# Wavelet attention block followed by a shared expert and routed experts

A Trainium2 kernel in raw Bass, and a series of changes to it. Each change is traced through the code, then its result is given.

For an input of 2 × 1024 tokens `NT` is 16 and `LAST` is 3, and the shared expert runs over four token groups with `SHT` = 2 hidden tiles each. For each group PE's `shared_up` fills `bank[0]` to `bank[3]`, ACT turns them into `sgate` and `sh_up`, Pool multiplies these into `sh_hid`, PE's `shared_down` writes `bank[4]`, ACT's `keep_down` copies it to `sh_down`, and Pool's `shared_add` adds it to `x1`. For the routed experts, vector and PE build the row tables, Pool gathers rows into a ring of `GBUF` = 6 buffers, PE transposes and multiplies them, and `down` accumulates expert `e` in `bank[3 + e % 2]`. Each engine follows its own queue, and counting semaphores such as `s_shupe`, `s_shhid`, `s_shout`, `s_shdn` and `s_base` order the engines against each other.

## The inputs

The reference program's inputs, by name, type and shape:

~~~text
L0_attn_x: float32 [2, 1024, 128]
L0_attn_h_filter: float32 [4, 128]
L0_attn_g_filter: float32 [4, 128]
L0_attn_h_synth: float32 [4, 128]
L0_attn_g_synth: float32 [4, 128]
L0_attn_norm_gamma: float32 [128]
L0_attn_norm_beta: float32 [128]
L0_ffn_gate_w: float32 [16, 128]
L0_ffn_up_w: float32 [16, 512, 128]
L0_ffn_up_b: float32 [16, 512]
L0_ffn_gw: float32 [16, 512, 128]
L0_ffn_gb: float32 [16, 512]
L0_ffn_down_w: float32 [16, 128, 512]
L0_ffn_down_b: float32 [16, 128]
L0_ffn_sh_gate_w: float32 [256, 128]
L0_ffn_sh_up_w: float32 [256, 128]
L0_ffn_sh_down_w: float32 [128, 256]
~~~

## The kernel

This version passes the check below. Parts that the changes do not touch are left out, as marked.

~~~python
from contextlib import ExitStack
import concourse.bass as bass
from concourse import mybir
ALU = mybir.AluOpType
ACT = mybir.ActivationFunctionType
AX = mybir.AxisListType
F32 = mybir.dt.float32
F16 = mybir.dt.float16
BF16 = mybir.dt.bfloat16
I32 = mybir.dt.int32
U32 = mybir.dt.uint32
U16 = mybir.dt.uint16
P = 128
LN_EPS = 1e-5
ATTN_EPS = 1e-6
HEAD = 8
def wavelet_attention_moe(nc, x, packed, weights, shared, down_b, out):
    NB, SEQ, C = x.shape
    TOK = NB * SEQ
    E, _, KINDS, FT, _ = weights.shape
    SHT = shared.shape[1] // KINDS
    CAP = -(-TOK * 2 // E)
    BLK = TOK // 256
    BPB = BLK // NB
    NT = TOK // P
    N1, N2 = SEQ // 2, SEQ // 4
    ROW = C + E
    GBUF = 6
    CH = CAP // P
    BITS = 30
    LOW = 14
    HI = 16
    h_rows = nc.dram_tensor("h_rows", [TOK, ROW], F32)
    ctx = ExitStack()
    with ctx:
        ctx.enter_context(nc.allow_low_precision(reason="exact integers"))
        def sb(name, shape, dt=F32):
            return ctx.enter_context(nc.sbuf_tensor(name, shape, dt))
        def sem(name):
            return ctx.enter_context(nc.semaphore(name))
        bank = [ctx.enter_context(nc.psum_tensor(f"bank{i}", [P, 512], F32)) for i in range(8)]
# ... lines 42 to 68 left out
        def carve(n, base=None):
            if base is not None:
                at[0] = base
            a = area[:, at[0]:at[0] + n]
            at[0] += n
            return a
# ... lines 75 to 102 left out
        SGB = 1024 // CAP
        sgate_e = sgate[:, :, :].rearrange("p t n -> p (t n)").rearrange("p (s n) -> p s n", n=CAP)
        UP_BANKS = [bank[i] for i in (0, 1, 2, 6, 7)]
        def up_bank(q):
            return UP_BANKS[q % len(UP_BANKS)]
# ... lines 108 to 179 left out
        s_shdn = sem("s_shdn")
        s_shupe = sem("s_shupe")
        s_shsil = sem("s_shsil")
        s_shhid = sem("s_shhid")
# ... lines 184 to 211 left out
        PHASE = ((1, 0), (0, 1), (1, 1), (0, 2))
        TAPS = (((0, 0), (1, 1), (2, 2)), ((3, 1), (4, 2)))
        def tap_sum(f, k):
            return (taps[:, 8 + 4 * f:9 + 4 * f], comb[:, f, 2:3], taps[:, 11 + 4 * f:12 + 4 * f],
                    comb[:, f, 0:1], comb[:, f, 1:2])[k]
        NORMS = [("x", 0), ("x", 1), ("t", 0), ("t", 1), ("x1", 0), ("t", 2), ("x1", 1), ("t", 3), ("x1", 2), ("x1", 3)]
        def norm_no(kind, g):
            return NORMS.index((kind, g)) + 1
        def norm_tiles_of(n):
            kind, g = NORMS[n - 1]
            return tiles(g) if kind == "x" else group(g)
        LAST = NT // 4 - 1
        def group(g):
            return slice(4 * g, 4 * g + 4)
        def psum_t(i):
            return bank[i // 4][:, (i % 4) * P:(i % 4 + 1) * P]
        def tiles(b):
            return slice(b * NT // NB, (b + 1) * NT // NB)
        ROUNDS = [b for b in range(BITS - LOW - 2, -1, -2)] + [b for b in range(LOW - 2, -1, -2)]
        PERIOD = 5
# ... lines 232 to 234 left out
            def load_x(b):
                sp.dma_start(x_tok[:, tiles(b), :].rearrange("p (k r) c -> p k (r c)", r=2),
                             x_v[:, b * BPB:(b + 1) * BPB, :]).then_inc(s_x[b], 16)
# ... lines 238 to 251 left out
                         down_b.rearrange("e c -> (e c)").partition_broadcast(P)).then_inc(s_db_in, 16)
            for n in range(NT // 4):
                sp.wait_ge(s_base, n + 1)
                sp.dma_start(out_v[:, 2 * n:2 * n + 2, :],
                             x1[:, 4 * n:4 * n + 4, :].rearrange("p (k r) c -> p k (r c)", r=2)).then_inc(s_store, 16)
            sp.wait_ge(s_hstore, 16 * NB)
            sp.wait_ge(s_store, 16 * (NT // 4))
            sp.wait_ge(s_scat, 16 * CH * E)
        @block.gpsimd
        def _(pool):
            step = [0]
            def link(ins):
                step[0] += 1
                ins.then_inc(s_pool, 1)
                pool.wait_ge(s_pool, step[0])
            link(pool.memset(ident[:, :], 0.0))
            pool.affine_select(out=ident[:, :], in_=ident[:, :], compare_op=ALU.not_equal, fill=1.0, base=0,
                               pattern=[[-1, P]], channel_multiplier=1).then_inc(s_ident, 1)
            pool.memset(half_pow[:, :], -0.5)
            pool.memset(xp[:, :, :, 0:1], 0.0)
            pool.memset(xp[:, :, :, N1 + 1:N1 + 2], 0.0)
            pool.memset(l1p[:, :, 0:1], 0.0)
            pool.memset(l1p[:, :, N1 + 1:N1 + 4], 0.0)
            for band, n in ((h1p, N1), (r1p, N1), (h2p, N2), (ap_, N2)):
                pool.memset(band[:, :, 0:1], 0.0)
                last = pool.memset(band[:, :, n + 1:n + 2], 0.0)
            last.then_inc(s_pad, 1)
            link(pool.memset(same8[:, :], 1.0))
            link(pool.affine_select(out=same8[:, :], in_=same8[:, :], compare_op=ALU.is_ge, fill=0.0, base=0,
                                    pattern=[[-8, 16], [0, 8]], channel_multiplier=1))
            link(pool.affine_select(out=same8[:, :], in_=same8[:, :], compare_op=ALU.is_ge, fill=0.0, base=7,
                                    pattern=[[8, 16], [0, 8]], channel_multiplier=-1))
            pool.tensor_copy(same8_bf[:, :], same8[:, :])
            pool.affine_select(out=earlier[:, :], in_=same8[:, :], compare_op=ALU.is_ge, fill=0.0, base=-1,
                               pattern=[[1, P]], channel_multiplier=-1)
            link(pool.memset(sel_lo[:, :], 1.0))
            link(pool.affine_select(out=sel_lo[:, :], in_=sel_lo[:, :], compare_op=ALU.is_ge, fill=0.0, base=0,
                                    pattern=[[1, P]], channel_multiplier=-8))
            link(pool.affine_select(out=sel_lo[:, :], in_=sel_lo[:, :], compare_op=ALU.is_ge, fill=0.0, base=7,
                                    pattern=[[-1, P]], channel_multiplier=8))
            pool.iota(token_no[:, :], pattern=[[1, 2], [256, BLK], [0, E]], base=0, channel_multiplier=2,
                      allow_small_or_imprecise_dtypes=True).then_inc(s_masks, 1)
            def norm_scale(n):
                w = norm_tiles_of(n)
                pool.wait_ge(s_stats, n)
                pool.tensor_tensor(rstd[:, w], var_eps[:, w], half_pow[:, w], ALU.pow).then_inc(s_rstd, 1)
            norm_scale(1)
            norm_scale(2)
            pool.wait_ge(s_const, 16)
            pool.wait_ge(s_xp, 4)
            acc, part = h1p[:, 1, 1:N1 + 1], sgate[:, 0, :]
            for k, (r, o) in enumerate(PHASE):
                dst = part if k else acc
                link(pool.tensor_tensor(dst, xp[:, r, 1, o:o + N1], taps[:, 4 + k:5 + k].to_broadcast([P, N1]), ALU.mult))
                if k:
                    ins = pool.tensor_tensor(acc, acc, part, ALU.add)
                    if k < 3:
                        link(ins)
            ins.then_inc(s_h1p, 1)
            pool.wait_ge(s_xnv, NB)
            pool.wait_ge(s_xna, NB)
            pool.tensor_tensor(x_tok[:, :, :], x_tok[:, :, :],
                               beta_bc.unsqueeze(1).to_broadcast([P, NT, C]), ALU.add).then_inc(s_xb, 1)
            for n in range(3, len(NORMS) + 1):
                norm_scale(n)
            def shared_add(n):
                pool.wait_ge(s_shdn, n + 1)
                x1_n = x1[:, group(n), :].rearrange("p i c -> p (i c)")
                pool.tensor_tensor(x1_n, sh_down[:, :], x1_n, ALU.add).then_inc(s_base, 1)
            pool.wait_ge(s_hna, LAST + 1)
            pool.wait_ge(s_hnv, 1)
            for n in range(LAST + 1):
                for t in range(SHT):
                    pool.wait_ge(s_shsil, SHT * n + t + 1)
                    pool.wait_ge(s_shupe, SHT * n + t + 1)
                    if n >= 2:
                        pool.wait_ge(s_shout, n - 1)
                    pool.tensor_tensor(sh_hid[:, n % 2, t, :], sh_up[:, t, :], sgate[:, t, :], ALU.mult).then_inc(s_shhid, 1)
                if n:
                    shared_add(n - 1)
            def gather(e):
                g, k = divmod(e, 8)
                if e % 8 == 0:
                    pool.wait_ge(s_rows, g + 1)
                if e >= GBUF:
                    pool.wait_ge(s_eo, CH * (e - GBUF + 1))
                for c in range(CH):
                    pool.indirect_dma_start(out=gath[:, e % GBUF, c, :], out_offset=None, in_=h_rows[:, :],
                                            in_offset=bass.IndirectOffsetOnAxis(ap=rows[:, g, c, k:k + 1], axis=0),
                                            ).then_inc(s_gath[e % GBUF], 16)
            def scatter(e):
                g, k = divmod(e, 8)
                if e == 0:
                    pool.wait_ge(s_store, 16 * (NT // 4))
                else:
                    pool.wait_ge(s_scat, 16 * CH * e)
                for c in range(CH):
                    pool.wait_ge(s_eo, CH * e + c + 1)
                    pool.indirect_dma_start(out=out_rows, in_=eo[:, e % 2, c, :], in_offset=None,
                                            out_offset=bass.IndirectOffsetOnAxis(ap=rows[:, g, c, k:k + 1], axis=0),
                                            compute_op=ALU.add).then_inc(s_scat, 16)
            pool.wait_ge(s_hstore, 16 * NB)
            for e in range(GBUF - 1):
                gather(e)
                if e == 3:
                    shared_add(LAST)
            for e in range(E):
                if e + GBUF - 1 < E:
                    gather(e + GBUF - 1)
                scatter(e)
        def weigh(act, e):
            act.wait_ge(s_eb, e + 1)
            for c in range(CH):
                act.activation(eo[:, e % 2, c, :], eo[:, e % 2, c, :], ACT.Copy,
                               scale=gath[:, e % GBUF, c, C + e:C + e + 1]).then_inc(s_eo, 1)
        @block.scalar
        def _(act):
            def diagonals(first, scales):
                for k, scale in enumerate(scales):
                    last = act.activation(diag[:, first + k, :], ident[:, :], ACT.Copy, scale=scale)
                last.then_inc(s_diag, 1)
            def norm_tiles(those, dst, src):
                for i in those:
                    last = act.activation(dst(i), src(i), ACT.Identity, bias=shift[:, i:i + 1],
                                          scale=rstd[:, i:i + 1])
                return last
            def norm_x(b):
                act.wait_ge(s_shift, b + 1)
                norm_tiles(range(8 * b + 1, 8 * b + 8, 2), lambda i: xn_tok[:, i, :],
                           lambda i: x_tok[:, i, :]).then_inc(s_xna, 1)
            def keep_xp(b, r):
                act.wait_ge(s_xnT, 2 * b + r + 1)
                act.copy(xp[:, r, b, 1:N1 + 1], bank[2 * b + r][:, :]).then_inc(s_xp, 1)
            act.wait_ge(s_ident, 1)
            act.wait_ge(s_const, 16)
            diagonals(0, [taps[:, 4 + k:5 + k] for k in range(4)])
            norm_x(0)
            act.wait_ge(s_pad, 1)
            keep_xp(0, 0)
            keep_xp(0, 1)
            norm_x(1)
            keep_xp(1, 0)
            keep_xp(1, 1)
            act.wait_ge(s_comb, 1)
            diagonals(9, [tap_sum(1, k) for k in range(5)])
            diagonals(4, [tap_sum(0, k) for k in range(5)])
            act.wait_ge(s_h1, 1)
            act.copy(h1p[:, 0, 1:N1 + 1], bank[4][:, :]).then_inc(s_h1a, 1)
            act.wait_ge(s_l2, 1)
            act.activation(expf[:, :], l2f[:, :], ACT.Exp).then_inc(s_exp, 1)
            act.wait_ge(s_qvT, 1)
            act.copy(vT[:, :], bank[6][:, :]).then_inc(s_vT, 1)
            act.wait_ge(s_qvT, 2)
            act.copy(kT[:, :], bank[7][:, :]).then_inc(s_kT, 1)
            act.wait_ge(s_attnT, 2)
            act.copy(ap_[:, 1, 1:N2 + 1], bank[7][:, 0:N2]).then_inc(s_apa, 1)
            for b in range(NB):
                act.wait_ge(s_up2, b + 1)
                act.copy(r1p[:, b, 2:N1 + 2:2], bank[5 + b][:, 0:N2]).then_inc(s_r1a, 1)
            def normalise_sum(g):
                act.wait_ge(s_shift, norm_no("t", g))
                norm_tiles(range(4 * g, 4 * g + 4), lambda i: x1[:, i, :], psum_t).then_inc(s_aff, 1)
            def features(g):
                act.wait_ge(s_shift, norm_no("x1", g))
                norm_tiles(range(4 * g, 4 * g + (2 if g == LAST else 4)), lambda i: hrow[:, i, 0:C],
                           lambda i: x1[:, i, :]).then_inc(s_hna, 1)
            def keep_hT(g):
                act.wait_ge(s_hTp, g + 1)
                act.copy(hT[:, group(g), :].rearrange("p i t -> p (i t)"), bank[6 + g % 2][:, :]).then_inc(s_hT, 1)
            normalise_sum(0)
            normalise_sum(1)
            for g in range(LAST + 1):
                if g + 2 <= LAST:
                    normalise_sum(g + 2)
                features(g)
                if g:
                    keep_hT(g - 1)
            keep_hT(LAST)
            act.wait_ge(s_logit, 1)
            act.activation(sel[:, 0, :], bank[4][:, 0:256], ACT.Sigmoid).then_inc(s_score, 1)
            act.wait_ge(s_score, 1)
            act.copy(hrow[:, :, C:ROW].rearrange("p (k r) e -> p k r e", r=2),
                     sel[:, 0, :].rearrange("p (r e k) -> p k r e", r=2, e=E)).then_inc(s_hrow, 1)
            def keep_down(n):
                act.wait_ge(s_shout, n + 1)
                if n:
                    act.wait_ge(s_base, n)
                act.copy(sh_down[:, :], bank[4][:, :]).then_inc(s_shdn, 1)
            for n in range(LAST + 1):
                for t in range(SHT):
                    if n:
                        act.wait_ge(s_shhid, SHT * (n - 1) + t + 1)
                    act.wait_ge(s_shg, SHT * n + t + 1)
                    act.activation(sgate[:, t, :], bank[t][:, :], ACT.Silu).then_inc(s_shsil, 1)
                    act.wait_ge(s_shu, SHT * n + t + 1)
                    act.copy(sh_up[:, t, :], bank[2 + t][:, :]).then_inc(s_shupe, 1)
                if n:
                    keep_down(n - 1)
            keep_down(LAST)
            for q in range(E * FT):
                e, j = divmod(q, FT)
                act.wait_ge(s_gu, q + 1)
                if q >= SGB:
                    act.wait_ge(s_hid, q - SGB + 1)
                act.activation(sgate_e[:, q % SGB, :], up_bank(q)[:, CAP:2 * CAP], ACT.Silu,
                               bias=biasT[:, 1, j, e:e + 1]).then_inc(s_sil, 1)
                if j == 2 and e > 0:
                    weigh(act, e - 1)
            weigh(act, E - 1)
        @block.vector
        def _(dve):
            step = [0]
            def link(ins):
                step[0] += 1
                ins.then_inc(s_dve, 1)
                dve.wait_ge(s_dve, step[0])
            def row_stats(n, src):
                w = norm_tiles_of(n)
                for i in range(w.start, w.stop):
                    last = dve.bn_stats(stats[:, i, :], src(i))
                link(last)
                for i in range(w.start, w.stop):
                    last = dve.bn_aggr(mean_var[:, i, :], stats[:, i, :])
                link(last)
                dve.tensor_scalar(var_eps[:, w], mean_var[:, w, 1], LN_EPS, None, ALU.add).then_inc(s_stats, 1)
            def norm_shift(n):
                w = norm_tiles_of(n)
                dve.wait_ge(s_rstd, n)
                dve.scalar_tensor_tensor(shift[:, w], mean_var[:, w, 0], -1.0, rstd[:, w], ALU.mult, ALU.mult).then_inc(s_shift, 1)
            def norm_tiles(those, dst, src):
                for i in those:
                    last = dve.tensor_scalar(dst(i), src(i), rstd[:, i:i + 1], shift[:, i:i + 1], ALU.mult, ALU.add)
                return last
# ... lines 485 to 513 left out
            def level2(dst, t0):
                link(dve.tensor_scalar(dst, l1p[:, :, 0:N1:2], taps[:, t0:t0 + 1], None, ALU.mult))
                for k in range(1, 4):
                    ins = dve.scalar_tensor_tensor(dst, l1p[:, :, k:k + N1:2], taps[:, t0 + k:t0 + k + 1], dst,
                                                   ALU.mult, ALU.add)
                    if k < 3:
                        link(ins)
                return ins
# ... lines 522 to 557 left out
            def x1_t(i):
                return x1[:, i, :]
            def stats_of_sum(g):
                dve.wait_ge(s_up1, g + 1)
                row_stats(norm_no("t", g), psum_t)
            def block_out(g):
                dve.wait_ge(s_aff, g + 1)
                link(dve.tensor_tensor(x1[:, group(g), :], x1[:, group(g), :],
                                       gamma_bc.unsqueeze(1).to_broadcast([P, 4, C]), ALU.mult))
                if g == 0:
                    dve.wait_ge(s_xb, 1)
                dve.tensor_tensor(x1[:, group(g), :], x1[:, group(g), :], x_tok[:, group(g), :], ALU.add).then_inc(s_x1b, 1)
            def stats_of_x1(g):
                dve.wait_ge(s_x1b, g + 1)
                row_stats(norm_no("x1", g), x1_t)
            stats_of_sum(0)
            norm_shift(norm_no("t", 0))
            for g in range(LAST + 1):
                if g < LAST:
                    stats_of_sum(g + 1)
                block_out(g)
                if g:
                    norm_shift(norm_no("x1", g - 1))
                if g < LAST:
                    norm_shift(norm_no("t", g + 1))
                stats_of_x1(g)
            norm_shift(norm_no("x1", LAST))
            dve.wait_ge(s_shift, len(NORMS))
            norm_tiles(range(4 * LAST + 2, 4 * LAST + 4), lambda i: hrow[:, i, 0:C], x1_t).then_inc(s_hnv, 1)
            dve.wait_ge(s_scT, 1)
            link(dve.tensor_copy(score2[:, :].rearrange("p (t r) -> p r t", r=2),
# ... lines 589 to 647 left out
            def one_hot(dst, k, g):
                part = slot_h[:, k, :].rearrange("p (n e) -> p n e", e=8)[:, g::2, :]
                for a in range(HI):
                    last = dve.tensor_scalar(dst[:, g::2, a, :], part, float(a), None, ALU.is_equal)
                return last
            def times_token(g):
                lo = one_lo[:, g::2, :, :]
                tok_g = token_no[:, :].rearrange("p (n e) -> p n e", e=8)[:, g::2, :]
                return dve.tensor_tensor(lo, lo, tok_g.unsqueeze(2).to_broadcast([P, NT, HI, 8]), ALU.mult)
            def own_expert(g):
                dve.wait_ge(s_tab, g + 1)
                link(dve.tensor_tensor(ext[:, 0:P].rearrange("p (b e) -> p b e", e=8),
                                       bank[6 + g][:, 0:P].rearrange("p (b e) -> p b e", e=8),
                                       pick[:, :].unsqueeze(1).to_broadcast([P, HI, 8]), ALU.mult))
                dve.tensor_reduce(itab[:, g * HI:(g + 1) * HI], ext[:, 0:P].rearrange("p (b e) -> p b e", e=8), AX.X,
                                  ALU.add).then_inc(s_itab, 1)
            def keep_table(g):
                dve.wait_ge(s_itT, g + 1)
                dve.tensor_copy(itabT[:, g * P:(g + 1) * P], bank[5][0:HI, 0:P]).then_inc(s_itTe, 1)
            def slot_rows(g):
                dve.wait_ge(s_spread, g + 1)
                link(dve.tensor_tensor(ext[:, P:2 * P].rearrange("p (g e a) -> p g e a", g=CH, e=8),
                                       bank[5][:, P:2 * P].rearrange("p (g a e) -> p g e a", g=CH, e=8),
                                       pick[:, :].unsqueeze(1).unsqueeze(1).to_broadcast([P, CH, 8, 8]), ALU.mult))
                dve.tensor_reduce(rows[:, g, :, :].rearrange("p c e -> p (c e)"),
                                  ext[:, P:2 * P].rearrange("p (m a) -> p m a", a=8), AX.X, ALU.add).then_inc(s_rows, 1)
# ... lines 674 to 685 left out
            def keep_x(e):
                dve.wait_ge(s_xsT, e + 1)
                if e >= 2:
                    dve.wait_ge(s_gu, FT * (e - 1))
                dve.tensor_copy(xselT[:, e % 2, :], bank[5][:, 0:CAP]).then_inc(s_xs, 1)
            def add_bias(e):
                dve.wait_ge(s_dn, e + 1)
                if e >= 2:
                    dve.wait_ge(s_scat, 16 * CH * (e - 1))
                dve.tensor_tensor(eo[:, e % 2, :, :], bank[3 + e % 2][:, 0:CAP].rearrange("p (c d) -> p c d", c=CH),
                                  down_b_bc[:, e, :].unsqueeze(1).to_broadcast([P, CH, C]), ALU.add).then_inc(s_eb, 1)
# ... lines 697 to 711 left out
        def _(pe):
            pe.wait_ge(s_ident, 1)
            def stay_warm(n, spare):
                for _ in range(n):
                    pe.matmul(spare[:, 0:P], ident[:, :], ident[:, :], start=True, stop=True)
            stay_warm(18, bank[7])
            for b in range(NB):
                for r in range(2):
# ... lines 720 to 726 left out
            for k, (r, o) in enumerate(PHASE):
                last = pe.matmul(bank[4][:, :], diag[:, k, :], xp[:, r, 0, o:o + N1], start=(k == 0), stop=(k == 3))
            last.then_inc(s_h1, 1)
            def place(n, t):
                blk, par = divmod(4 * n + t, 2)
                return blk // BPB, par, (blk % BPB) * P, bank[n][:, t * P:(t + 1) * P]
            def add_xn(n):
                pe.wait_ge(s_xp, 2 * (n // 2) + 2)
                for t in range(4):
                    b, par, m0, dst = place(n, t)
                    pe.matmul(dst, xp[:, par, b, m0 + 1:m0 + 1 + P], ident[:, :], start=(t == 0), stop=False,
                              skip_group_check=True)
            def synth(n, those, band, d0):
                for t in those:
                    b, par, m0, dst = place(n, t)
                    for k, o in TAPS[par]:
                        last = pe.matmul(dst, band[:, b, m0 + o:m0 + o + P], diag[:, d0 + k, :], start=False,
                                         stop=(d0 == 4 and o == 2), skip_group_check=True)
                return last
            def synth2_high(n, those=range(4)):
                if n // 2 == 0:
                    pe.wait_ge(s_h1a, 1)
                else:
                    pe.wait_ge(s_h1p, 1)
                pe.wait_ge(s_diag, 2)
                synth(n, those, h1p, 9)
            def synth2_low(n):
                pe.wait_ge(s_diag, 3)
                pe.wait_ge(s_r1v, n // 2 + 1)
                pe.wait_ge(s_r1a, n // 2 + 1)
                synth(n, range(4), r1p, 4).then_inc(s_up1, 1)
            add_xn(0)
            add_xn(1)
            synth2_high(0)
            pe.wait_ge(s_l2, 1)
            for k in range(4):
                last = pe.transpose(bank[6][:, k * P:(k + 1) * P], l2f[:, k * P:(k + 1) * P], ident[:, :])
            last.then_inc(s_qvT, 1)
            add_xn(2)
            pe.wait_ge(s_q, 1)
            for k in range(4):
                last = pe.transpose(bank[7][:, k * P:(k + 1) * P], qf[:, k * P:(k + 1) * P], ident[:, :])
            last.then_inc(s_qvT, 1)
            add_xn(3)
            pe.wait_ge(s_vT, 1)
            pe.wait_ge(s_kT, 1)
            for b in range(NB):
                for k in range(2):
                    o = (2 * b + k) * P
                    last = pe.matmul(bank[6][:, b * P:(b + 1) * P], kT[:, o:o + P], vT[:, o:o + P],
                                     start=(k == 0), stop=(k == 1))
            last.then_inc(s_kv, 1)
            synth2_high(1, (0, 1))
            pe.wait_ge(s_kvm, 1)
            for b in range(NB):
                for t in range(2):
                    o = (2 * b + t) * P
                    last = pe.matmul(bank[6 + b][:, t * (C + 16):(t + 1) * (C + 16)], qf[:, o:o + P], kvz[:, b, :],
                                     start=True, stop=True)
            last.then_inc(s_nd, 1)
            pe.wait_ge(s_h2, 1)
            for k, o in TAPS[0]:
                last = pe.matmul(bank[4][:, :], diag[:, 9 + k, :], h2p[:, :, o:o + N2], start=(k == 0), stop=(o == 2))
            last.then_inc(s_up2h, 1)
            for b in range(NB):
                pe.wait_ge(s_attn, b + 1)
                for t in range(2):
                    last = pe.transpose(bank[6 + b][:, t * P:(t + 1) * P], attn_tok[:, b, t, :], ident[:, :])
                last.then_inc(s_attnT, 1)
            def synth1_odd(b, band, d0):
                for k, o in TAPS[1]:
                    last = pe.matmul(bank[5 + b][:, 0:N2], diag[:, d0 + k, :], band[:, b, o:o + N2],
                                     start=(d0 == 9 and k == 3), stop=(d0 == 4 and o == 2), skip_group_check=True)
                return last
            synth1_odd(0, h2p, 9)
            pe.wait_ge(s_diag, 3)
            pe.wait_ge(s_apv, 1)
            synth1_odd(0, ap_, 4).then_inc(s_up2, 1)
            synth1_odd(1, h2p, 9)
            synth2_low(0)
            pe.wait_ge(s_apa, 1)
            synth1_odd(1, ap_, 4).then_inc(s_up2, 1)
            synth2_high(1, (2, 3))
            synth2_low(1)
            for n in (2, 3):
                synth2_high(n)
                synth2_low(n)
            def features_T(n):
                pe.wait_ge(s_hna, n + 1)
                if n == LAST:
                    pe.wait_ge(s_hnv, 1)
                if n >= 2:
                    pe.wait_ge(s_hT, n - 1)
                for t in range(4):
                    last = pe.transpose(bank[6 + n % 2][:, t * P:(t + 1) * P], hrow[:, 4 * n + t, 0:C], ident[:, :])
                last.then_inc(s_hTp, 1)
            def router(n):
                pe.wait_ge(s_hT, n + 1)
                for i in range(4 * n, 4 * n + 4):
                    blk, par = divmod(i, 2)
                    o = par * P + blk
                    last = pe.matmul(bank[4][:, o:par * P + P:BLK], hT[:, i, :], gate_wT, start=True, stop=True)
                return last
            WARM_T = (8, 8, 2, 4)
            WARM_1 = 2
            WARM_I, WARM_E, WARM_S, WARM_L, WARM_C = 0, 0, 3, 3, 3
            for g in range(LAST + 1):
                pe.wait_ge(s_x1b, g + 1)
                stay_warm(WARM_T[g], bank[5])
                features_T(g)
                if g:
                    router(g - 1)
            last = router(LAST)
            last.then_inc(s_logit, 1)
            stay_warm(WARM_L, bank[6])
            pe.wait_ge(s_score, 1)
            for r in range(2):
                last = pe.transpose(bank[5][:, r * P:(r + 1) * P], sel[:, 0, r * P:(r + 1) * P], ident[:, :])
            last.then_inc(s_scT, 1)
            pe.wait_ge(s_masks, 1)
            def count(n):
                pe.wait_ge(s_cnt, n)
                pe.matmul(bank[5][:, 509:512], same8_bf[:, :], cnt[:, 0:3], start=True, stop=True).then_inc(s_tot, 1)
            def shared_up(n, t, kind):
                if n:
                    pe.wait_ge((s_shsil, s_shupe)[kind], SHT * (n - 1) + t + 1)
                rhs = hT[:, 4 * n:4 * n + 4, :].rearrange("p i t -> p (i t)")
                pe.matmul(bank[2 * kind + t][:, :], sh_wT[:, 2 * kind + t, :], rhs, start=True,
                          stop=True).then_inc((s_shg, s_shu)[kind], 1)
            def shared_down(n, t):
                pe.wait_ge(s_shhid, SHT * (n + 1))
                if n:
                    pe.wait_ge(s_shdn, n)
                for k in range(SHT):
                    last = pe.matmul(bank[4][:, t * P:(t + 1) * P], sh_hid[:, n % 2, k, t * P:(t + 1) * P], sh_wT[:, 4 + k, :],
                                     start=(k == 0), stop=(k == SHT - 1))
                if t == 3:
                    last.then_inc(s_shout, 1)
            stay_warm(WARM_C, bank[6])
            pe.wait_ge(s_shw, 16)
            pe.wait_ge(s_scT, 1)
            for r in range(len(ROUNDS)):
                count(r + 1)
                n, part = divmod(r, PERIOD)
                if n < LAST and part < 4:
                    shared_up(n, part // 2, part % 2)
                    if n:
                        shared_down(n - 1, part)
                else:
                    stay_warm(WARM_S, bank[6])
            pe.wait_ge(s_cnt, len(ROUNDS) + 1)
            pe.matmul(bank[5][:, 510:511], earlier[:, :], cnt[:, 1:2], start=True, stop=True)
            pe.matmul(bank[5][:, 511:512], same8_bf[:, :], cnt[:, 1:2], start=True, stop=False)
            pe.matmul(bank[5][:, 511:512], earlier[:, :], cnt[:, 2:3], start=False, stop=True).then_inc(s_tot, 1)
            pe.wait_ge(s_pos, 1)
            for r in range(2):
                pe.matmul(bank[5][:, r * P:(r + 1) * P], score2[:, r:256:2], ident[:, :], start=True, stop=False)
                last = pe.matmul(bank[5][:, r * P:(r + 1) * P], sel[:, 4, r:256:2], ident[:, :], start=False, stop=True)
            last.then_inc(s_posT, 1)
            for t in range(4):
                shared_down(LAST - 1, t)
                shared_up(LAST, t // 2, t % 2)
            stay_warm(WARM_I, bank[6])
            def table(g):
                pe.wait_ge(s_hot, g + 1)
                for i in range(NT):
                    n = 2 * i + g
                    last = pe.matmul(bank[6 + g][:, 0:P], one_hi[:, n, :, :].rearrange("p a e -> p (a e)"),
                                     one_lo[:, n, :, :].rearrange("p b e -> p (b e)"), start=(i == 0), stop=(i == NT - 1))
                last.then_inc(s_tab, 1)
            def turn_table(g):
                pe.wait_ge(s_itab, g + 1)
                pe.transpose(bank[5][0:HI, 0:P], itab[:, g * HI:(g + 1) * HI], ident[:, :]).then_inc(s_itT, 1)
            def spread(g):
                pe.wait_ge(s_itTe, g + 1)
                pe.matmul(bank[5][:, P:2 * P], sel_lo[:, :], itabT[:, g * P:(g + 1) * P], start=True,
                          stop=True).then_inc(s_spread, 1)
            table(0)
            turn_table(0)
            spread(0)
            table(1)
            pe.wait_ge(s_shupe, SHT * (LAST + 1))
            stay_warm(WARM_1, bank[3])
            pe.wait_ge(s_rows, 1)
            turn_table(1)
            spread(1)
            def turn_x(e):
                pe.wait_ge(s_gath[e % GBUF], 16 * CH * (e // GBUF + 1))
                if e == 0:
                    pe.wait_ge(s_rows, 2)
                else:
                    pe.wait_ge(s_xs, e)
                for c in range(CH):
                    last = pe.transpose(bank[5][:, c * P:(c + 1) * P], gath[:, e % GBUF, c, 0:C], ident[:, :])
                last.then_inc(s_xsT, 1)
            LAG = 3
            def down(q):
                e, j = divmod(q, FT)
                pe.wait_ge(s_hid, q + 1)
                if q == FT:
                    pe.wait_ge(s_base, NT // 4)
                if j == 0 and e >= 2:
                    pe.wait_ge(s_eb, e - 1)
                for c in range(CH):
                    last = pe.matmul(bank[3 + e % 2][:, c * P:(c + 1) * P], hidden[:, e % 2, j, c * P:(c + 1) * P],
                                     wT[:, e, 2, j, :], start=(j == 0 and c == 0), stop=(j == FT - 1),
                                     skip_group_check=True)
                if j == FT - 1:
                    last.then_inc(s_dn, 1)
            stay_warm(WARM_E, bank[3])
            for t in range(4):
                shared_down(LAST, t)
            turn_x(0)
            for q in range(E * FT):
                e, j = divmod(q, FT)
                if j == 0:
                    pe.wait_ge(s_wT[e], 16)
                    pe.wait_ge(s_xs, e + 1)
                if q >= len(UP_BANKS):
                    pe.wait_ge(s_hid, q - len(UP_BANKS) + 1)
                pe.matmul(up_bank(q)[:, 0:CAP], wT[:, e, 0, j, :], xselT[:, e % 2, :], start=True, stop=True)
                pe.matmul(up_bank(q)[:, CAP:2 * CAP], wT[:, e, 1, j, :], xselT[:, e % 2, :], start=True,
                          stop=True).then_inc(s_gu, 1)
                if q >= LAG:
                    down(q - LAG)
                if j == 1 and e + 1 < E:
                    turn_x(e + 1)
            for q in range(E * FT - LAG, E * FT):
                down(q)
_OUTS = [((2, 1024, 128), 'float32')]
def _laid_out(inputs):
    import numpy as np
    v = {k: np.asarray(a) for k, a in inputs.items()}
    attn = lambda n: v["L0_attn_" + n]
    ffn = lambda n: v["L0_ffn_" + n]
    E, F, D = ffn("up_w").shape
    ft, sh = F // 128, ffn("sh_up_w").shape[0] // 128
    bias = [b.reshape(E, ft, 128).transpose(2, 1, 0).reshape(128, ft * E) for b in (ffn("up_b"), ffn("gb"))]
    packed = np.concatenate([attn(n).T for n in ("h_filter", "g_filter", "h_synth", "g_synth")]
                            + [ffn("gate_w").T] + bias
                            + [np.broadcast_to(attn(n), (128, D)) for n in ("norm_gamma", "norm_beta")], axis=1)
    rise = [w.reshape(E, ft, 128, D).transpose(0, 3, 1, 2) for w in (ffn("up_w"), ffn("gw"))]
    fall = ffn("down_w").reshape(E, D, ft, 128).transpose(0, 3, 2, 1)
    weights = np.stack(rise + [fall], axis=2)
    s_rise = [w.reshape(sh, 128, D).transpose(2, 0, 1) for w in (ffn("sh_gate_w"), ffn("sh_up_w"))]
    s_fall = ffn("sh_down_w").reshape(D, sh, 128).transpose(2, 1, 0)
    shared = np.concatenate(s_rise + [s_fall], axis=1)
    return {n: np.ascontiguousarray(a) for n, a in (("x", attn("x")), ("packed", packed), ("weights", weights),
                                                    ("shared", shared), ("down_b", ffn("down_b")))}
def kernel(**inputs):
    import numpy as _np
    import concourse.bacc as _bacc
    from concourse import mybir as _mybir
    from concourse.bass_utils import run_bass_kernel_spmd as _run
    nc = _bacc.Bacc("TRN2", target_bir_lowering=False, num_devices=1)
    arrays, args = {}, []
    for name, a in _laid_out(inputs).items():
        arrays[f"in_{name}_dram"] = a
        args.append(nc.dram_tensor(f"in_{name}_dram", a.shape, _mybir.dt.from_np(a.dtype), kind="ExternalInput").ap())
    for i, (shape, dtype) in enumerate(_OUTS):
        dt = _mybir.dt.from_np(_np.dtype(dtype))
        args.append(nc.dram_tensor(f"out_{i}_dram", shape, dt, kind="ExternalOutput").ap())
    wavelet_attention_moe(nc, *args)
    r = _run(nc, [arrays], core_ids=[0])
    return r.results[0]["out_0_dram"]
~~~

## The check

Each version is built for the chip and then run in the instruction-level simulator with its race detector on. The run must end, and the outputs must be finite and agree with the reference within bounds. A version can fail by a data race (a PSUM bank conflict among them), a semaphore race, a deadlock, NaN or inf, wrong values, a read of memory that it has not written, or a refusal by the build. The simulator fills memory that was never written with NaN and refuses most reads of bytes that still belong to an earlier tile.

## Change 1, to the kernel above

~~~diff
--- before.py
+++ after.py
@@ -828,8 +828,8 @@
                     last = pe.matmul(bank[4][:, o:par * P + P:BLK], hT[:, i, :], gate_wT, start=True, stop=True)
                 return last
             WARM_T = (8, 8, 2, 4)
-            WARM_1 = 2
-            WARM_I, WARM_E, WARM_S, WARM_L, WARM_C = 0, 0, 3, 3, 3
+            WARM_1 = 8
+            WARM_I, WARM_E, WARM_S, WARM_L, WARM_C = 4, 0, 3, 3, 3
             for g in range(LAST + 1):
                 pe.wait_ge(s_x1b, g + 1)
                 stay_warm(WARM_T[g], bank[5])
@@ -886,7 +886,7 @@
             for t in range(4):
                 shared_down(LAST - 1, t)
                 shared_up(LAST, t // 2, t % 2)
-            stay_warm(WARM_I, bank[6])
+            stay_warm(WARM_I, bank[4])
             def table(g):
                 pe.wait_ge(s_hot, g + 1)
                 for i in range(NT):
~~~

The change raises `WARM_1` from 2 to 8 and `WARM_I` from 0 to 4, and points the `WARM_I` matmuls at `bank[4]` instead of `bank[6]`. Two things are to be checked: whether the `WARM_1` matmuls write `bank[3]` only after `act.copy` has read its last `shared_up` result, and whether the `WARM_I` matmuls write `bank[4]` only when no unread `shared_down` result lies there.

`act.copy(sh_up[:, t, :], bank[2 + t][:, :])` reads `bank[3]` at `t = 1` and raises `s_shupe` once per copy. Four groups of two copies make 8, and the eighth is ACT's last read of `bank[3]`. `pe.wait_ge(s_shupe, SHT * (LAST + 1))` asks for 8 in front of `stay_warm(WARM_1, bank[3])`, so eight matmuls there are ordered as well as two.

`shared_down(LAST - 1, 3)` completes group 2 in `bank[4]` and raises `s_shout` to 3. Its reader, `keep_down(2)`, stands on ACT's queue behind the group 3 work that waits for `s_shg` and `s_shu` at 8, so it comes after `shared_up(LAST, 1, 1)`. That is PE's last matmul before `stay_warm(WARM_I, bank[4])`, and the helper itself contains no wait. PE asks for `s_shdn` 3, the sign that the copy is done, only in `shared_down(LAST, t)`, after `table(1)`.

Four identity products can therefore enter `bank[4][:, 0:P]` before or during the copy. They overwrite unread sums, and the Trainium skill's PSUM page counts access by two engines to one bank and quadrant at the same time as a collision.

Verdict: it fails with a data race.

Result: the version failed with a data race.

~~~text
PsumBankConflict: PSUM bank conflict (core 0): Activation READ(bank4) and the earlier PE WRITE(bank4) both use PSUM bank 4, partitions 0-31, and nothing orders them: the earlier instruction is PE instruction #302 and engine Activation is only synchronized with PE instructions through #298. Two engines may not access one 2048-byte PSUM bank within the same 32-partition quadrant at the same time, reads included and whether or not their bytes overlap (here partitions 0-127 on PE and 0-127 on Activation): the bank is one single-ported RAM per partition and the hardware does not arbitrate. On trn2 the NEFF runs to completion and NRT reports TRAINIUM_NC_ERROR_TYPE_PSUM_COLLISION (NRT_EXEC_COMPLETED_WITH_ERR, code 1004), a colliding read can return corrupted data and a colliding Activation or DVE write is mostly dropped; measured for every pairing of a PE write, an Activation read or write and a DVE read or write in one block, clean across quadrants and across banks. Order the two with a semaphore wait, or put them on different banks. (neuron-cc's scheduler fences such pairs, in a pass concourse does not run; Tile serializes the accesses to each PSUM bank.)
[cut]
~~~

## Change 2, to the kernel above

~~~diff
--- before.py
+++ after.py
@@ -353,7 +353,7 @@
             pool.wait_ge(s_hstore, 16 * NB)
             for e in range(GBUF - 1):
                 gather(e)
-                if e == 3:
+                if e == 1:
                     shared_add(LAST)
             for e in range(E):
                 if e + GBUF - 1 < E:
@@ -828,7 +828,6 @@
                     last = pe.matmul(bank[4][:, o:par * P + P:BLK], hT[:, i, :], gate_wT, start=True, stop=True)
                 return last
             WARM_T = (8, 8, 2, 4)
-            WARM_1 = 2
             WARM_I, WARM_E, WARM_S, WARM_L, WARM_C = 0, 0, 3, 3, 3
             for g in range(LAST + 1):
                 pe.wait_ge(s_x1b, g + 1)
@@ -886,7 +885,7 @@
             for t in range(4):
                 shared_down(LAST - 1, t)
                 shared_up(LAST, t // 2, t % 2)
-            stay_warm(WARM_I, bank[6])
+            stay_warm(WARM_I, bank[4])
             def table(g):
                 pe.wait_ge(s_hot, g + 1)
                 for i in range(NT):
@@ -904,9 +903,9 @@
             table(0)
             turn_table(0)
             spread(0)
+            for t in range(4):
+                shared_down(LAST, t)
             table(1)
-            pe.wait_ge(s_shupe, SHT * (LAST + 1))
-            stay_warm(WARM_1, bank[3])
             pe.wait_ge(s_rows, 1)
             turn_table(1)
             spread(1)
@@ -934,8 +933,6 @@
                 if j == FT - 1:
                     last.then_inc(s_dn, 1)
             stay_warm(WARM_E, bank[3])
-            for t in range(4):
-                shared_down(LAST, t)
             turn_x(0)
             for q in range(E * FT):
                 e, j = divmod(q, FT)
~~~

The change moves `shared_down(LAST, t)` ahead of `table(1)`, removes the `WARM_1` matmuls with their `s_shupe` wait, retargets the empty `WARM_I` call, and runs `shared_add(LAST)` after `gather(1)`. Two things are to be checked: whether `down` first writes `bank[3]` after `act.copy` has read it, and whether every wait between `shared_down(LAST, t)`, `keep_down(LAST)` and `shared_add(LAST)` can be met.

`down(0)` has `e = 0` and writes `bank[3 + e % 2]`, which is `bank[3]`. The moved `shared_down(LAST, t)` begins with `pe.wait_ge(s_shhid, SHT * (n + 1))`, a count of 8. Pool issues the multiply that gives the eighth `s_shhid` only after `pool.wait_ge(s_shupe, SHT * n + t + 1)`, also 8, and the eighth `s_shupe` is the copy that reads `bank[3]` for group 3. Matmuls start and complete in program order, as the Trainium skill's TensorE page states, and `down(0)` stands behind `shared_down(LAST, t)`. Its write follows the read.

`shared_down(LAST, t)` also needs `s_shdn` 3 from `keep_down(2)`, which needs `s_shout` 3 and `s_base` 2, both from earlier groups. `keep_down(LAST)` needs `s_shout` 4 from the moved loop and `s_base` 3 from `shared_add(2)`, issued before any gather. `shared_add(LAST)` needs `s_shdn` 4 and stands behind `gather(0)` and `gather(1)`. These need `s_rows` 1 from `slot_rows(0)`, which needs the `s_spread` of `spread(0)`, ahead of the moved loop on PE. Each wait leads back to earlier work, and no circle forms.

Verdict: it passes the check.

Result: the version passed the check.

## Change 3, on top of change 2

~~~diff
--- before.py
+++ after.py
@@ -828,6 +828,7 @@
                     last = pe.matmul(bank[4][:, o:par * P + P:BLK], hT[:, i, :], gate_wT, start=True, stop=True)
                 return last
             WARM_T = (8, 8, 2, 4)
+            WARM_1 = 8
             WARM_I, WARM_E, WARM_S, WARM_L, WARM_C = 0, 0, 3, 3, 3
             for g in range(LAST + 1):
                 pe.wait_ge(s_x1b, g + 1)
@@ -903,9 +904,9 @@
             table(0)
             turn_table(0)
             spread(0)
-            for t in range(4):
-                shared_down(LAST, t)
             table(1)
+            pe.wait_ge(s_shupe, SHT * (LAST + 1))
+            stay_warm(WARM_1, bank[3])
             pe.wait_ge(s_rows, 1)
             turn_table(1)
             spread(1)
@@ -933,6 +934,8 @@
                 if j == FT - 1:
                     last.then_inc(s_dn, 1)
             stay_warm(WARM_E, bank[3])
+            for t in range(4):
+                shared_down(LAST, t)
             turn_x(0)
             for q in range(E * FT):
                 e, j = divmod(q, FT)
~~~

The change returns `shared_down(LAST, t)` to just before `turn_x(0)` and puts an `s_shupe` wait and eight warm matmuls on `bank[3]` after `table(1)`, leaving `shared_add(LAST)` after `gather(1)`. Two things are to be checked: whether PE reaches `shared_down(LAST, t)` without needing a gather queued behind `shared_add(LAST)`, and whether the `s_shupe` count covers the last read of `bank[3]`.

On PE, `shared_down(LAST, t)` now follows `spread(1)` and precedes `turn_x(0)`. Its own waits are `s_shhid` 8, from Pool's last multiply, and `s_shdn` 3, from `keep_down(2)`; Pool issues that multiply before its first gather. The table steps in front of it wait for `s_hot`, `s_itab`, `s_itTe` and `s_rows`, the counts of the row tables on the vector queue. The first PE wait on `s_gath` is in `turn_x(0)`, behind the loop, and asks for `16 * CH` from `gather(0)`. On Pool, `gather(0)` and `gather(1)` stand ahead of `shared_add(LAST)`, which needs `s_shdn` 4. PE reaches `s_shout` 4 without a gather, `keep_down(LAST)` gives the fourth `s_shdn`, and Pool goes on to `gather(2)`.

The warm matmuls write `bank[3][:, 0:P]` behind `pe.wait_ge(s_shupe, SHT * (LAST + 1))`. ACT raises `s_shupe` once per copy, in the order `t = 0`, `t = 1` of groups 0 to 3. Count 8 is `t = 1` of group 3, the last copy from `bank[3]`, so the eight writes come after that read.

Verdict: it passes the check.

Result: the version passed the check.

## Change 4, on top of change 3

~~~diff
--- before.py
+++ after.py
@@ -353,7 +353,7 @@
             pool.wait_ge(s_hstore, 16 * NB)
             for e in range(GBUF - 1):
                 gather(e)
-                if e == 1:
+                if e == 3:
                     shared_add(LAST)
             for e in range(E):
                 if e + GBUF - 1 < E:
~~~

The change moves the Pool queue's `shared_add(LAST)` from after `gather(1)` to after `gather(3)`. Two things are to be checked: whether the gathers now ahead of `shared_add(LAST)` can be issued without anything that waits for its `s_base` increment, and whether `down` at `q == FT` writes `bank[4]` only after `keep_down(LAST)` has read it.

`gather(e)` waits for `s_rows` only when `e % 8 == 0` and for `s_eo` only when `e >= GBUF`, with `GBUF = 6`. Among the gathers 0 to 3, `gather(0)` alone has a wait, `s_rows` 1, which `slot_rows(0)` raises after `spread(0)`; `gather(2)` and `gather(3)` are issued without one. The fourth `s_base` is asked for by the last output store on the sync queue and by PE at `q == FT`, and through `s_store` by `scatter(0)`, which follows on Pool. The four gathers need none of these. `shared_add(LAST)` then needs `s_shdn` 4, which `keep_down(LAST)` gives after `s_shout` 4 and `s_base` 3, and PE runs `shared_down(LAST, t)` before any wait on `s_gath`.

At `q == FT`, `down` has `e = 1`, `j = 0` and writes `bank[3 + e % 2]`, which is `bank[4]`, behind `pe.wait_ge(s_base, NT // 4)`, a count of 4. The fourth `s_base` comes from the add issued after `pool.wait_ge(s_shdn, n + 1)` with `n = 3`. The fourth `s_shdn` is raised by the ACT copy that reads `bank[4]`, so the read is complete before the write.

Verdict: it passes the check.

Result: the version passed the check.

## Change 5, on top of change 2

~~~diff
--- before.py
+++ after.py
@@ -353,7 +353,7 @@
             pool.wait_ge(s_hstore, 16 * NB)
             for e in range(GBUF - 1):
                 gather(e)
-                if e == 1:
+                if e == 3:
                     shared_add(LAST)
             for e in range(E):
                 if e + GBUF - 1 < E:
@@ -828,6 +828,7 @@
                     last = pe.matmul(bank[4][:, o:par * P + P:BLK], hT[:, i, :], gate_wT, start=True, stop=True)
                 return last
             WARM_T = (8, 8, 2, 4)
+            WARM_1 = 12
             WARM_I, WARM_E, WARM_S, WARM_L, WARM_C = 0, 0, 3, 3, 3
             for g in range(LAST + 1):
                 pe.wait_ge(s_x1b, g + 1)
@@ -903,9 +904,8 @@
             table(0)
             turn_table(0)
             spread(0)
-            for t in range(4):
-                shared_down(LAST, t)
             table(1)
+            stay_warm(WARM_1, bank[3])
             pe.wait_ge(s_rows, 1)
             turn_table(1)
             spread(1)
@@ -933,6 +933,8 @@
                 if j == FT - 1:
                     last.then_inc(s_dn, 1)
             stay_warm(WARM_E, bank[3])
+            for t in range(4):
+                shared_down(LAST, t)
             turn_x(0)
             for q in range(E * FT):
                 e, j = divmod(q, FT)
~~~

The change moves `shared_add(LAST)` after `gather(3)`, returns `shared_down(LAST, t)` to just before `turn_x(0)`, and issues twelve warm matmuls on `bank[3]` directly after `table(1)`. Two things are to be checked: whether the warm matmuls are ordered after the `act.copy` that reads the last `shared_up` result from `bank[3]`, and whether `shared_down(LAST, t)` can run before anything that waits on `shared_add(LAST)`.

`shared_up(LAST, 1, 1)` writes the last hidden tile into `bank[3]`, and ACT copies it out under `s_shu` 8, raising `s_shupe` to 8. PE then passes `table(0)`, `turn_table(0)`, `spread(0)` and `table(1)`, whose waits are `s_hot`, `s_itab` and `s_itTe`, counts of the vector engine's row tables. The counts PE holds that speak for ACT's copies are older: `shared_up(LAST, 1, 1)` waited for `s_shupe` at 2 × 2 + 1 + 1 = 6, and `shared_down(LAST - 1, t)` for `s_shhid` at 6 and `s_shdn` at 2. None of them reaches group 3.

`stay_warm(WARM_1, bank[3])` follows `table(1)` directly. Twelve matmuls write `bank[3][:, 0:P]` while the copy for group 3 can still be reading, or before it starts. The count that would cover it, `s_shhid` 8, is asked for in `shared_down(LAST, t)`, which now stands behind these matmuls.

The other place closes: `shared_down(LAST, t)` needs `s_shhid` 8 and `s_shdn` 3, both produced ahead of the gathers, and it precedes `turn_x(0)` on PE. PE's writes and ACT's read of `bank[3]` remain unordered.

Verdict: it fails with a data race.

Result: the version failed with a data race.

~~~text
PsumBankConflict: PSUM bank conflict (core 0): PE WRITE(bank3) and the earlier Activation READ(bank3) both use PSUM bank 3, partitions 0-31, and nothing orders them: the earlier instruction is Activation instruction #87 and engine PE is only synchronized with Activation instructions through #83. Two engines may not access one 2048-byte PSUM bank within the same 32-partition quadrant at the same time, reads included and whether or not their bytes overlap (here partitions 0-127 on Activation and 0-127 on PE): the bank is one single-ported RAM per partition and the hardware does not arbitrate. On trn2 the NEFF runs to completion and NRT reports TRAINIUM_NC_ERROR_TYPE_PSUM_COLLISION (NRT_EXEC_COMPLETED_WITH_ERR, code 1004), a colliding read can return corrupted data and a colliding Activation or DVE write is mostly dropped; measured for every pairing of a PE write, an Activation read or write and a DVE read or write in one block, clean across quadrants and across banks. Order the two with a semaphore wait, or put them on different banks. (neuron-cc's scheduler fences such pairs, in a pass concourse does not run; Tile serializes the accesses to each PSUM bank.)
[cut]
~~~

## Change 6, on top of change 2

~~~diff
--- before.py
+++ after.py
@@ -353,7 +353,7 @@
             pool.wait_ge(s_hstore, 16 * NB)
             for e in range(GBUF - 1):
                 gather(e)
-                if e == 1:
+                if e == 3:
                     shared_add(LAST)
             for e in range(E):
                 if e + GBUF - 1 < E:
@@ -828,6 +828,7 @@
                     last = pe.matmul(bank[4][:, o:par * P + P:BLK], hT[:, i, :], gate_wT, start=True, stop=True)
                 return last
             WARM_T = (8, 8, 2, 4)
+            WARM_1 = 8
             WARM_I, WARM_E, WARM_S, WARM_L, WARM_C = 0, 0, 3, 3, 3
             for g in range(LAST + 1):
                 pe.wait_ge(s_x1b, g + 1)
@@ -933,6 +934,8 @@
                 if j == FT - 1:
                     last.then_inc(s_dn, 1)
             stay_warm(WARM_E, bank[3])
+            for t in range(4):
+                shared_down(LAST, t)
             turn_x(0)
             for q in range(E * FT):
                 e, j = divmod(q, FT)
~~~

The change moves `shared_add(LAST)` after `gather(3)`, defines `WARM_1`, and adds a `shared_down(LAST, t)` loop before `turn_x(0)` while keeping the one before `table(1)`. Two things are to be checked: whether each write of `bank[4]` by the added loop is ordered against the `keep_down(LAST)` read, and whether the `s_shout` count still matches what its waiters expect.

The loop before `table(1)` already computes group 3 into `bank[4]` and raises `s_shout` to 4 at `t == 3`. That lets `keep_down(LAST)` go, once `s_base` is 3, with `act.copy(sh_down[:, :], bank[4][:, :])`, and the end of this copy raises `s_shdn` to 4. The added loop before `turn_x(0)` calls the same function with `n = 3`, so its four tiles again wait for `s_shhid` 8 and `pe.wait_ge(s_shdn, n)`, a count of 3. Both were met for the first loop, and `s_shdn` 3 reaches no further than the copy of group 2. Between the loops PE waits for `s_hot`, `s_rows`, `s_itab` and `s_itTe`, counts of the row tables.

The matmul for `t = 0` with `start=True` can therefore enter `bank[4]` while `keep_down(LAST)` reads it. That the operands give the same sums again does not help, since the two engines can use one bank at once.

The other place closes: `s_shout` ends at 5, its waits are `wait_ge` with at most 4, and a surplus satisfies them. `WARM_1` is defined and not used. PE's rewrite and ACT's read of `bank[4]` stay unordered.

Verdict: it fails with a data race.

Result: the version failed with a data race.

~~~text
PsumBankConflict: PSUM bank conflict (core 0): PE WRITE(bank4) and the earlier Activation READ(bank4) both use PSUM bank 4, partitions 0-31, and nothing orders them: the earlier instruction is Activation instruction #89 and engine PE is only synchronized with Activation instructions through #88. Two engines may not access one 2048-byte PSUM bank within the same 32-partition quadrant at the same time, reads included and whether or not their bytes overlap (here partitions 0-127 on Activation and 0-127 on PE): the bank is one single-ported RAM per partition and the hardware does not arbitrate. On trn2 the NEFF runs to completion and NRT reports TRAINIUM_NC_ERROR_TYPE_PSUM_COLLISION (NRT_EXEC_COMPLETED_WITH_ERR, code 1004), a colliding read can return corrupted data and a colliding Activation or DVE write is mostly dropped; measured for every pairing of a PE write, an Activation read or write and a DVE read or write in one block, clean across quadrants and across banks. Order the two with a semaphore wait, or put them on different banks. (neuron-cc's scheduler fences such pairs, in a pass concourse does not run; Tile serializes the accesses to each PSUM bank.)
[cut]
~~~
